# A change to a kernel

A Trainium2 kernel in Tile for eight cores. Each change is traced through the code before it is run; then its result is given, and at the end why.

## The inputs

From the reference program:

~~~python
kernel_name = 'mk_adj_ffn_d1_adj_r2_ac410e'
~~~

The reference program's inputs, by name, type and shape, before any split over the cores:

~~~text
x: bfloat16 [1354, 512]
adj: bfloat16 [1354, 1354]
L0_gnn_weight: bfloat16 [512, 512]
L0_gnn_bias: bfloat16 [512]
L0_ffn_norm_w: bfloat16 [512]
L0_ffn_w_macro: bfloat16 [4, 512]
L0_ffn_w_micro: bfloat16 [4, 2, 512]
L0_ffn_w1: bfloat16 [8, 1024, 512]
L0_ffn_w2: bfloat16 [8, 512, 1024]
~~~

## The kernel

This version passes the check below.

~~~python
import concourse.bass as bass
from concourse import mybir
BF = mybir.dt.bfloat16
F32 = mybir.dt.float32
I32 = mybir.dt.int32
ACT = mybir.ActivationFunctionType
OP = mybir.AluOpType
AX = mybir.AxisListType
ET = mybir.EngineType
G8 = [list(range(8))]
N, D, E, F = 1354, 512, 8, 1024
T, C = 85, 64
TP = 86
JT = [128] * 10 + [74]
EULER = 2.718281828459045
DAS = (384, 256)
LATE = (3, 1)
PCS = ((0,), (1,), (2, 3))
NC = 33
OFF = 172
def first_row(nc, eng, pid):
    row = eng.snap(pid * 170 - ((pid + 1) // 8) * 6)
    return nc.s_assert_within(row, 0, 1184, skip_runtime_bounds_check_because="the core index is 0 to 7")
def input_shard_spec():
    return {}
def kernel(tc, ins, outs):
    nc = tc.nc
    PSUM = bass.MemoryType.PSUM
    with (
        tc.tile_pool(name="sb", bufs=1) as sb,
        tc.tile_pool(name="mm", bufs=4, space=PSUM) as pmm,
        tc.tile_pool(name="mp", bufs=2, space=PSUM) as pmp,
        tc.tile_pool(name="zt", bufs=2, space=PSUM) as pzt,
        tc.manual_schedule(engines={ET.PE, ET.DVE, ET.Activation, ET.Pool, ET.SP}),
    ):
        body(nc, tc, ins, outs, sb, pmm, pmp, pzt)
def body(nc, tc, ins, outs, sb, pmm, pmp, pzt):
    x, adj = ins["x"], ins["adj"]
    wg, bg = ins["L0_gnn_weight"], ins["L0_gnn_bias"]
    nw, wma, wmi = ins["L0_ffn_norm_w"], ins["L0_ffn_w_macro"], ins["L0_ffn_w_micro"]
    w1, w2 = ins["L0_ffn_w1"], ins["L0_ffn_w2"]
    out = outs[0]
    pe, dve, act, pool = nc.tensor, nc.vector, nc.scalar, nc.gpsimd
    def mm():
        return pmm.tile([128, 512], F32, name="mm", tag="mm")
    def tpt():
        return pmm.tile([128, 1024], BF, name="tpt", tag="mm")
    def mpt():
        return pmp.tile([128, 512], F32, name="mp", tag="mp")
    def ztt():
        return pzt.tile([128, 512], F32, name="zt", tag="zt")
    def mat(o, lhsT, rhs, start, stop):
        pe.matmul(o, lhsT=lhsT, rhs=rhs, start=start, stop=stop, skip_group_check=True)
    pact = act.partition_id()
    xa = sb.tile([128, 11, D], BF, name="xa")
    adjr = sb.tile([T, 2, N], BF, name="adjr")
    xo = sb.tile([T, 2, D], BF, name="xo")
    wgs = sb.tile([128, 4, D], BF, name="wgs")
    r13 = sb.tile([13, D], BF, name="r13")
    wb = sb.tile([2, D], BF, name="wb")
    cs = sb.tile([2, 2 * T], BF, name="cs")
    w1n = sb.tile([128, 8, D], BF, name="w1n")
    w2n = sb.tile([128, 4, F], BF, name="w2n")
    def load_x(eng, a, b):
        eng.dma_start(out=xa[:, a:b, :], in_=x[a * 128 : b * 128, :].rearrange("(t p) d -> p t d", p=128))
    load_x(nc.sync, 0, 2)
    load_x(nc.sync, 2, 4)
    pw = nc.sync.snap(nc.sync.partition_id())
    load_x(nc.sync, 8, 10)
    load_x(nc.sync, 6, 8)
    nc.sync.dma_start(out=xa[:74, 10, :], in_=x[1280:1354, :])
    rs_s = first_row(nc, nc.sync, pw)
    nc.sync.dma_start(out=xo[:], in_=x[bass.ds(rs_s, 170), :].rearrange("(p h) d -> p h d", h=2))
    nc.sync.dma_start(out=wgs[:], in_=wg[:, :].rearrange("(k p) d -> p k d", p=128))
    nc.sync.dma_start(out=w1n[:], in_=w1[bass.ds(pw, 1), :, :].rearrange("o (t p) d -> p (o t) d", p=128))
    nc.sync.dma_start(out=w2n[:], in_=w2[bass.ds(pw, 1), :, :].rearrange("o (t p) f -> p (o t) f", p=128))
    rs_a = first_row(nc, act, pact)
    act.dma_start(out=adjr[:], in_=adj[bass.ds(rs_a, 170), :].rearrange("(p h) j -> p h j", h=2))
    load_x(act, 4, 6)
    zero = sb.tile([128, D], BF, name="zero")
    dve.memset(zero[:], 0.0)
    ident = sb.tile([128, 128], BF, name="ident")
    pool.memset(ident[:], 0.0)
    pool.affine_select(out=ident[:], in_=ident[:], compare_op=OP.not_equal, fill=1.0, base=0,
                       pattern=[[-1, 128]], channel_multiplier=1)
    eps5 = sb.tile([128, 1], F32, name="eps5")
    pool.memset(eps5[:], 1e-5)
    pool.dma_start(out=r13[0:4, :], in_=wma[:, :])
    pool.dma_start(out=r13[4:12, :], in_=wmi[:, :, :].rearrange("g e d -> (g e) d"))
    pool.dma_start(out=r13[12:13, :], in_=nw[:].unsqueeze(0))
    pool.dma_start(out=wb[1:2, :], in_=bg[:].unsqueeze(0))
    eps6 = sb.tile([128, 1], F32, name="eps6")
    pool.memset(eps6[:], 1e-6)
    pool.memset(cs[:], 1.0)
    ones = sb.tile([128, 170], BF, name="ones")
    pool.memset(ones[:], 1.0)
    omean = sb.tile([128, 128], BF, name="omean")
    pool.memset(omean[:], -1.0 / D)
    tri = sb.tile([T, T], BF, name="tri")
    pool.affine_select(out=tri[:], in_=ones[:T, :T], compare_op=OP.is_ge, fill=0.0, base=0,
                       pattern=[[1, T]], channel_multiplier=-1)
    pool.affine_select(out=tri[:], in_=tri[:], compare_op=OP.not_equal, fill=OFF + 1.0, base=0,
                       pattern=[[1, T]], channel_multiplier=-1)
    iot = sb.tile([T, C], BF, name="iot")
    pool.iota(iot[:], pattern=[[1, C]], base=OFF + 1, channel_multiplier=0, allow_small_or_imprecise_dtypes=True)
    tie = sb.tile([T, 4, 4], F32, name="tie")
    pool.memset(tie[:], 0.0)
    pool.affine_select(out=tie[:], in_=tie[:], compare_op=OP.is_gt, fill=1e-37, base=0,
                       pattern=[[1, 4], [-1, 4]], channel_multiplier=0)
    eul = sb.tile([T, 2, 8], F32, name="eul")
    pool.memset(eul[:], EULER)
    wf = [sb.tile([128, 4, NC], F32, name=f"wf{L}") for L in range(2)]
    wxh = [sb.tile([128, 4, NC], BF, name=f"wxh{L}") for L in range(2)]
    wxl = [sb.tile([128, 4, NC], BF, name=f"wxl{L}") for L in range(2)]
    pool.memset(wf[0][:, :, 32:33], -1.0 / D)
    pool.memset(wf[1][:, :, 32:33], 0.0)
    def router_w(L, base):
        g4 = base[:, :, 0:4]
        e2 = base[:, :, 4:12].rearrange("p k (g e) -> p k g e", e=2)
        pool.tensor_tensor(wf[L][:, :, 0:16].rearrange("p k (g h) -> p k g h", g=4), g4.unsqueeze(2).to_broadcast([128, 4, 4, 4]),
                           g4.unsqueeze(3).to_broadcast([128, 4, 4, 4]), OP.subtract)
        pool.tensor_tensor(wf[L][:, :, 16:20], e2[:, :, :, 0], e2[:, :, :, 1], OP.subtract)
        pool.tensor_copy(wf[L][:, :, 20:32], base)
        pool.tensor_copy(wxh[L][:], wf[L][:])
        pool.tensor_tensor(wxl[L][:], wf[L][:], wxh[L][:], OP.subtract)
    warm = sb.tile([128, 1], F32, name="warm")
    act.activation(warm[:], eps5[:], ACT.Sqrt)
    def pe_warm_on(w, n):
        for i in range(n):
            mat(w[:, 64:512], zero[:, 0:128], zero[:, 64:512], False, True)
    def pe_warm(n):
        w = ztt()
        for i in range(n):
            mat(w[:], zero[:, 0:128], zero[:], True, True)
    st = sb.tile([128, 11, 6], F32, name="st")
    mv = sb.tile([128, 11, 2], F32, name="mv")
    acc = sb.tile([128, 11, 2], F32, name="acc")
    junk = sb.tile([128, D], BF, name="junk")
    rst = sb.tile([128, 11], F32, name="rst")
    adjS = sb.tile([128, 11, 2 * T], BF, name="adjS")
    def stats(j):
        P = JT[j]
        dve.bn_stats(st[:P, j, :], xa[:P, j, :])
        dve.bn_aggr(mv[:P, j, :], st[:P, j, :])
    def stats_act(j):
        P = JT[j]
        act.activation(junk[:P, :], xa[:P, j, :], ACT.Identity, scale=1.0 / D, accum_out=acc[:P, j, 0:1])
        act.activation(junk[:P, :], xa[:P, j, :], ACT.Square, scale=D ** -0.5, accum_out=acc[:P, j, 1:2])
    def var_dve(j):
        P = JT[j]
        dve.tensor_tensor(acc[:P, j, 0:1], acc[:P, j, 0:1], acc[:P, j, 0:1], OP.mult)
        dve.tensor_tensor(mv[:P, j, 1:2], acc[:P, j, 1:2], acc[:P, j, 0:1], OP.subtract)
    def sqrt(j0, j1):
        P = JT[j0]
        act.activation(rst[:P, j0:j1], mv[:P, j0:j1, 1], ACT.Sqrt, bias=eps5[:P, :])
    def recip(j0, j1):
        P = JT[j0]
        dve.reciprocal(rst[:P, j0:j1], rst[:P, j0:j1])
    adj_bank = {}
    def adj_tr(t, a, b):
        for j in range(a, b):
            P = JT[j]
            for h in range(2):
                o = ((j - a) * 2 + h) * TP
                adj_bank[j] = t, o - h * TP
                pe.transpose(t[:P, o : o + T], adjr[:, h, j * 128 : j * 128 + P], ident[:T, :T])
    def evac(eng, *js):
        for j in js:
            P = JT[j]
            t, o = adj_bank[j]
            src = t[:P, o : o + 2 * TP].rearrange("p (h t) -> p h t", t=TP)[:, :, 0:T]
            dst = adjS[:P, j, :].rearrange("p (h t) -> p h t", h=2)
            if eng is act:
                act.activation(dst, src, ACT.Identity, scale=rst[:P, j : j + 1])
            else:
                dve.tensor_scalar(dst, src, rst[:P, j : j + 1], None, OP.mult)
    ax = [mm(), mm()]
    def ax_mm(*js):
        for j in js:
            P = JT[j]
            for k in range(4):
                mat(ax[k // 2][:, (k % 2) * 170 : (k % 2) * 170 + 170], xa[:P, j, k * 128 : (k + 1) * 128],
                    adjS[:P, j], j == 0 and k % 2 == 0, j == 7)
    pe_warm(10)
    stats(0)
    stats(1)
    stats(2)
    stats_act(3)
    sqrt(0, 3)
    var_dve(3)
    recip(0, 3)
    adj_tr(pmp.tile([128, 1024], BF, name="at0", tag="mp"), 0, 5)
    adj_tr(pmp.tile([128, 1024], BF, name="at1", tag="mp"), 5, 10)
    adj_tr(tpt(), 10, 11)
    evac(act, 0, 1, 2)
    stats(4)
    stats(5)
    stats_act(9)
    sqrt(3, 6)
    ax_mm(0, 1, 2)
    pe_warm(2)
    xtp = [ztt(), ztt()]
    for db in range(4):
        o = (db % 2) * 170
        for h in range(2):
            mat(xtp[db // 2][:, o + h * T : o + h * T + T], xo[:, h, db * 128 : (db + 1) * 128], ident[:T, :T], db % 2 == 0 and h == 0, False)
    wrT = sb.tile([128, 4, 13], F32, name="wrT")
    wrf = sb.tile([128, 4, 12], F32, name="wrf")
    t = tpt()
    for k in range(4):
        pe.transpose(t[:, k * 14 : k * 14 + 13], r13[:, k * 128 : (k + 1) * 128], ident[:13, :13])
    stats(8)
    recip(3, 6)
    evac(act, 3, 4, 5)
    stats(6)
    var_dve(9)
    dve.tensor_copy(wrT[:], t[:, 0:56].rearrange("p (k c) -> p k c", c=14)[:, :, 0:13])
    pool.tensor_tensor(wrf[:], wrT[:, :, 0:12], wrT[:, :, 12:13].to_broadcast([128, 4, 12]), OP.mult)
    wnh = sb.tile([128, 4, 24], BF, name="wnh")
    pool.tensor_copy(wnh[:, :, 0:12], wrf[:])
    pool.tensor_tensor(wnh[:, :, 12:24], wrf[:], wnh[:, :, 0:12], OP.subtract)
    sqrt(8, 10)
    sqrt(6, 7)
    ax_mm(3, 4, 5)
    stats(10)
    recip(8, 10)
    recip(6, 7)
    evac(act, 8)
    sqrt(10, 11)
    evac(act, 9, 6)
    stats(7)
    sqrt(7, 8)
    wcm = pmp.tile([128, 512], F32, name="wcm", tag="mp")
    for k in range(4):
        mat(wcm[0:1, :], omean[:, 0:1], wgs[:, k, :], k == 0, k == 3)
    wm = pmm.tile([128, 512], F32, name="wm", tag="mm")
    for k in range(4):
        mat(wm[:, 0:24], omean[:], wnh[:, k, :], k == 0, k == 3)
    ax_mm(8, 9, 6)
    recip(10, 11)
    evac(dve, 10)
    recip(7, 8)
    evac(dve, 7)
    ax_mm(10, 7)
    wms = sb.tile([128, 24], F32, name="wms")
    wc = sb.tile([128, 4, 12], F32, name="wc")
    dve.tensor_copy(wms[:], wm[:, 0:24])
    pool.tensor_tensor(wms[:, 0:12], wms[:, 0:12], wms[:, 12:24], OP.add)
    pool.tensor_tensor(wc[:], wrf[:], wms[:, 0:12].unsqueeze(1).to_broadcast([128, 4, 12]), OP.add)
    router_w(0, wc[:])
    router_w(1, wrf[:])
    w1T = sb.tile([128, 4, F], BF, name="w1T")
    w2T = sb.tile([128, 8, D], BF, name="w2T")
    def w_tr(i, t):
        if i < 4:
            for f in range(8):
                pe.transpose(t[:, f * 128 : (f + 1) * 128], w1n[:, f, i * 128 : (i + 1) * 128], ident[:])
        else:
            f0 = 2 * (i - 4)
            for f in range(2):
                for k in range(4):
                    pe.transpose(t[:, f * 512 + k * 128 : f * 512 + (k + 1) * 128],
                                 w2n[:, k, (f0 + f) * 128 : (f0 + f + 1) * 128], ident[:])
    def w_out(i, t, eng):
        f0 = 2 * (i - 4)
        dst = w1T[:, i, :] if i < 4 else w2T[:, f0 : f0 + 2, :].rearrange("p f d -> p (f d)")
        if eng is act:
            act.copy(dst, t[:])
        else:
            eng.tensor_copy(dst, t[:])
    axT = sb.tile([128, 4, 2 * T], BF, name="axT")
    act.copy(axT[:, 0:2, :].rearrange("p k t -> p (k t)"), ax[0][:, 0:340])
    dve.tensor_copy(axT[:, 2:4, :].rearrange("p k t -> p (k t)"), ax[1][:, 0:340])
    act.copy(wb[0:1, :], wcm[0:1, :])
    wt0 = tpt()
    w_tr(0, wt0)
    w_out(0, wt0, act)
    cm = mm()
    for db in range(4):
        o = (db % 2) * 170
        for k in range(4):
            mat(xtp[db // 2][:, o : o + 170], wgs[:, k, db * 128 : (db + 1) * 128], axT[:, k, :], False, False)
        if db == 0:
            for k in range(4):
                mat(cm[0:1, 0:170], ones[:, 0:1], axT[:, k, :], k == 0, k == 3)
            dve.tensor_copy(cs[0:1, :], cm[0:1, 0:170])
        if db % 2:
            for d2 in (db - 1, db):
                o = (d2 % 2) * 170
                mat(xtp[db // 2][:, o : o + 170], wb[:, d2 * 128 : (d2 + 1) * 128], cs[:], False, True)
    sel_st = [dict(), dict()]
    def evac_zT(L, zt):
        s = sel_st[L]
        s["zT"] = sb.tile([128, 4, 2 * T], BF, name=f"zT{L}")
        return s["zT"]
    def logits(L, lg, ks, first, last):
        zT = sel_st[L]["zT"]
        for k in ks:
            for h in range(2):
                for w in (wxh, wxl):
                    mat(lg[:T, h * 64 : h * 64 + NC], zT[:, k, h * T : (h + 1) * T], w[L][:, k, :],
                        first and k == ks[0] and h == 0 and w is wxh, last and k == ks[-1] and w is wxl)
    def select(L, lg, early, after):
        s = sel_st[L]
        lm = s["lm"] = sb.tile([T, 2, 13], F32, name=f"lm{L}")
        df = sb.tile([T, 2, 4, 4], F32, name=f"df{L}")
        rank = sb.tile([T, 2, 4], F32, name=f"rank{L}")
        sel = sb.tile([T, 2, 4, 2], F32, name=f"sel{L}")
        mask = sb.tile([T, 2, 4, 2], BF, name=f"mask{L}")
        lgv = lg[:T, 0:128].rearrange("p (h c) -> p h c", h=2)
        dve.tensor_tensor(df[:], lgv[:, :, 0:16].rearrange("p h (g e) -> p h g e", g=4),
                          tie[:].unsqueeze(1).to_broadcast([T, 2, 4, 4]), OP.is_ge)
        dve.tensor_scalar(sel[:, :, :, 0], lgv[:, :, 16:20], 0.0, None, OP.is_ge)
        dve.tensor_reduce(rank[:], df[:], AX.X, OP.add)
        dve.tensor_scalar(sel[:, :, :, 1], lgv[:, :, 16:20], 0.0, None, OP.is_lt)
        early()
        dve.scalar_tensor_tensor(mask[:], rank[:].unsqueeze(3).to_broadcast([T, 2, 4, 2]), 2.0, sel[:], OP.is_lt, OP.mult)
        dve.tensor_copy(lm[:], lgv[:, :, 20:33])
        mk = mask[:].rearrange("p h g e -> p h (g e)")
        cum = mm()
        mat(cum[:T, 0:8], tri[:], mk[:, 0, :], True, True)
        mat(cum[:T, 8:16], tri[:], mk[:, 1, :], True, False)
        mat(cum[:T, 8:16], ones[:T, :T], mk[:, 0, :], False, True)
        S = sb.tile([T, 2, 4, 8, 16], BF, name=f"S{L}")
        for h in range(2):
            mat(cum[:T, 16:24], ones[:T, :T], mk[:, h, :], h == 0, h == 1)
        s["cnt"] = sb.tile([1, 1], I32, name=f"cnt{L}")
        s["cnts"] = sb.tile([1, 8], I32, name=f"cnts{L}")
        after()
        l = lm[:, :, 0:4]
        m = lm[:, :, 4:12].rearrange("p h (g e) -> p h g e", e=2)
        s.update(l=l, m=m, rank=rank, sel=sel, S=S, cum=cum, mk=mk, pos=cum[:T, 0:16].rearrange("p (h e) -> p h e", h=2))
    def onehot(L, h, eng=dve, s0=0, s1=4):
        s = sel_st[L]
        sh = [T, s1 - s0, 8, 16]
        eng.tensor_tensor(s["S"][:, h, s0:s1], s["pos"][:, h, :].unsqueeze(1).unsqueeze(3).to_broadcast(sh),
                          iot[:].rearrange("p (s c) -> p s c", c=16)[:, s0:s1].unsqueeze(2).to_broadcast(sh), OP.is_equal)
    def dispatch(L, zn, during):
        s = sel_st[L]
        s["zn"] = zn
        s["cums"] = sb.tile([T, 24], F32, name=f"cums{L}")
        dve.tensor_copy(s["cums"][:], s["cum"][:T, 0:24])
        s["over"] = sb.tile([T, 2, 8], F32, name=f"over{L}")
        dve.tensor_reduce(s["cnt"][:], s["cums"][0:1, 16:24], AX.X, OP.max)
        dve.tensor_copy(s["cnts"][:], s["cums"][0:1, 16:24])
        S = s["S"]
        cp = [mm() for k in range(4)]
        comp = [sb.tile([128, 8, len(ks), 4, 16], BF, name=f"comp{L}{i}") for i, ks in enumerate(PCS)]
        recv = [sb.tile([128, 8, len(ks), C], BF, name=f"recv{L}{i}") for i, ks in enumerate(PCS)]
        with tc.collective(replica_groups=G8, shared_outs=[r[:] for r in recv], sems=len(PCS)) as cc:
            for k in range(4):
                mat(cp[k][:], zn[0][:, k * 128 : (k + 1) * 128], S[:, 0].rearrange("p s e c -> p (s e c)"), True, False)
            for k in range(4):
                mat(cp[k][:], zn[1][:, k * 128 : (k + 1) * 128], S[:, 1].rearrange("p s e c -> p (s e c)"), False, True)
            n = []
            for i, ks in enumerate(PCS):
                for kk, k in enumerate(ks):
                    src = cp[k][:].rearrange("p (s e c) -> p e s c", s=4, e=8)
                    nws = wrT[:, k, 12:13]
                    if k % 2:
                        dve.tensor_scalar(comp[i][:, :, kk], src, nws, None, OP.mult)
                    else:
                        act.activation(comp[i][:, :, kk], src, ACT.Identity, scale=nws)
                n.append(cc.remote_dma_broadcast_einops(recv[i][:].rearrange("p r k c -> p r (k c)"),
                                                      comp[i][:].rearrange("p e k s c -> p e (k s c)"),
                                                      remote_sem=cc.sems[i], rearrange="R p S f -> S p R f"))
            for i in range(len(PCS)):
                cc.wait_inc(cc.sems[i], n[i], acquire=[recv[i][:]])
            during()
        return recv
    def weights(L, r):
        s = sel_st[L]
        l, m, rank, sel, S = s["l"], s["m"], s["rank"], s["sel"], s["S"]
        dve.tensor_scalar(s["over"][:].rearrange("p h e -> p (h e)"), s["cums"][:, 0:16], float(OFF + C), None, OP.is_gt)
        mx = sb.tile([T, 2], F32, name=f"mx{L}")
        ex = sb.tile([T, 2, 4], F32, name=f"ex{L}")
        sm = sb.tile([T, 2], F32, name=f"sm{L}")
        um = sb.tile([T, 2, 4], F32, name=f"um{L}")
        ue = sb.tile([T, 2, 4, 2], F32, name=f"ue{L}")
        cw = sb.tile([T, 2, 8], F32, name=f"cw{L}")
        ud = sb.tile([T, 2, 4], F32, name=f"ud{L}")
        rb = lambda n: r.unsqueeze(2).to_broadcast([T, 2, n])
        dve.tensor_reduce(mx[:], l, AX.X, OP.max)
        dve.tensor_reduce(um[:], m, AX.X, OP.max)
        dve.tensor_tensor(ex[:], l, mx[:].unsqueeze(2).to_broadcast([T, 2, 4]), OP.subtract)
        dve.tensor_tensor(ue[:], m, um[:].unsqueeze(3).to_broadcast([T, 2, 4, 2]), OP.subtract)
        dve.tensor_tensor(ex[:], ex[:], rb(4), OP.mult)
        dve.tensor_tensor(ue[:], ue[:], r.unsqueeze(2).unsqueeze(3).to_broadcast([T, 2, 4, 2]), OP.mult)
        pool.tensor_tensor(ex[:], eul[:, :, 0:4], ex[:], OP.pow)
        pool.tensor_tensor(ue[:].rearrange("p h g e -> p h (g e)"), eul[:], ue[:].rearrange("p h g e -> p h (g e)"), OP.pow)
        dve.tensor_reduce(sm[:], ex[:], AX.X, OP.add)
        dve.reciprocal(sm[:], sm[:])
        dve.tensor_tensor(ex[:], ex[:], sm[:].unsqueeze(2).to_broadcast([T, 2, 4]), OP.mult)
        dve.scalar_tensor_tensor(ex[:], rank[:], 2.0, ex[:], OP.is_lt, OP.mult)
        dve.tensor_reduce(sm[:], ex[:], AX.X, OP.add)
        dve.tensor_scalar(sm[:], sm[:], 1e-9, None, OP.add)
        dve.reciprocal(sm[:], sm[:])
        dve.tensor_tensor(ex[:], ex[:], sm[:].unsqueeze(2).to_broadcast([T, 2, 4]), OP.mult)
        dve.tensor_reduce(um[:], ue[:], AX.X, OP.add)
        dve.reciprocal(um[:], um[:])
        dve.tensor_scalar(ud[:], um[:], 1e-9, None, OP.add)
        dve.reciprocal(ud[:], ud[:])
        dve.tensor_tensor(um[:], um[:], ud[:], OP.mult)
        dve.tensor_tensor(ex[:], ex[:], um[:], OP.mult)
        dve.tensor_tensor(cw[:].rearrange("p h (g e) -> p h g e", e=2), ex[:].unsqueeze(3).to_broadcast([T, 2, 4, 2]), sel[:], OP.mult)
        Sw = sb.tile([T, 2, 4, 8, 16], BF, name=f"Sw{L}")
        for h in range(2):
            dve.tensor_tensor(Sw[:, h], S[:, h], cw[:, h, :].unsqueeze(1).unsqueeze(3).to_broadcast([T, 4, 8, 16]), OP.mult)
        s["Sw"], s["cw"] = Sw, cw
    a1T = sb.tile([128, 4, F], BF, name="oa1T")
    a2T = sb.tile([128, 8, D], BF, name="oa2T")
    def overflow(L, acc):
        s = sel_st[L]
        EALL = [ET.PE, ET.DVE, ET.Activation, ET.SP, ET.Pool]
        n = nc.values_load(s["cnt"][0:1, 0:1], engines=[ET.PE, ET.DVE, ET.Activation, ET.SP, ET.Pool],
                           skip_runtime_bounds_check_because="only compared")
        with tc.If(n > C, preferred_fallthrough_block=False):
            cwo = sb.tile([T, 8, 2], F32, name=f"cwo{L}")
            zT = sb.tile([128, 4, 2, T], BF, name=f"ozT{L}")
            a1, a2 = w1n, w2n
            oh = sb.tile([128, 8, 2 * T], BF, name=f"oh{L}")
            oy = sb.tile([T, D], F32, name=f"oy{L}")
            dve.tensor_tensor(cwo[:].rearrange("p e h -> p h e"), s["cw"][:], s["over"][:], OP.mult)
            t = pzt.tile([128, 1024], BF, name="ot", tag="zt")
            for k in range(4):
                for h in range(2):
                    pe.transpose(t[:, (k * 2 + h) * TP : (k * 2 + h) * TP + T], s["zn"][h][:, k * 128 : (k + 1) * 128], ident[:T, :T])
            for k in range(4):
                dve.tensor_scalar(zT[:, k], t[:, k * 2 * TP : (k * 2 + 2) * TP].rearrange("p (h t) -> p h t", t=TP)[:, :, 0:T],
                                  wrT[:, k, 12:13], None, OP.mult)
            with tc.For_i(0, 8) as e:
                ne = nc.values_load(s["cnts"][0:1, bass.ds(e, 1)], engines=EALL, skip_runtime_bounds_check_because="only compared")
                with tc.If(ne > C, preferred_fallthrough_block=False):
                    nc.sync.dma_start(out=a1[:], in_=w1[bass.ds(e, 1), :, :].rearrange("o (t p) d -> p (o t) d", p=128))
                    nc.sync.dma_start(out=a2[:], in_=w2[bass.ds(e, 1), :, :].rearrange("o (t p) f -> p (o t) f", p=128))
                    for k in range(4):
                        t = pzt.tile([128, 1024], BF, name="ot", tag="zt")
                        for f in range(8):
                            pe.transpose(t[:, f * 128 : (f + 1) * 128], a1[:, f, k * 128 : (k + 1) * 128], ident[:])
                        act.copy(a1T[:, k, :], t[:])
                    for f in range(0, 8, 2):
                        t = pzt.tile([128, 1024], BF, name="ot", tag="zt")
                        for i in range(2):
                            for k in range(4):
                                pe.transpose(t[:, i * 512 + k * 128 : i * 512 + (k + 1) * 128], a2[:, k, (f + i) * 128 : (f + i + 1) * 128], ident[:])
                        act.copy(a2T[:, f : f + 2, :].rearrange("p f d -> p (f d)"), t[:])
                    for f in range(8):
                        hp = ztt()
                        for k in range(4):
                            mat(hp[:, 0:170], a1T[:, k, f * 128 : (f + 1) * 128], zT[:, k].rearrange("p h t -> p (h t)"), k == 0, k == 3)
                        act.activation(oh[:, f, :], hp[:, 0:170], ACT.Silu)
                    for h in range(2):
                        yp = mpt()
                        for f in range(8):
                            mat(yp[:T, :], oh[:, f, h * T : (h + 1) * T], a2T[:, f, :], f == 0, f == 7)
                        dve.tensor_scalar(oy[:], yp[:T, :], cwo[:, bass.ds(e, 1), h], None, OP.mult)
                        dve.tensor_tensor(acc[:, h, :], acc[:, h, :], oy[:], OP.add)
    def make_P(L):
        s = sel_st[L]
        Pm = sb.tile([128, 4, 2, T], BF, name=f"Pm{L}")
        t = tpt()
        for ss in range(4):
            for h in range(2):
                o = (ss * 2 + h) * TP
                pe.transpose(t[:, o : o + T], s["Sw"][:, h, ss].rearrange("p e c -> p (e c)"), ident[:T, :T])
        dve.tensor_copy(Pm[:].rearrange("p s h t -> p (s h) t"), t[:, 0 : 8 * TP].rearrange("p (j t) -> p j t", t=TP)[:, :, 0:T])
        s["Pm"] = Pm
    def mlp_h(L, recv, mid):
        hT = sb.tile([128, 8, 4, 8, 16], BF, name=f"hT{L}")
        NB = 4
        def part(f, i, hp):
            for kk, k in enumerate(PCS[i]):
                mat(hp[:], w1T[:, k, f * 128 : (f + 1) * 128], recv[i][:, :, kk, :], k == 0, k == 3)
        def evac(f, hp):
            act.activation(hT[:, f].rearrange("p s r c -> p r s c"), hp[:].rearrange("p (r s c) -> p r s c", r=8, s=4), ACT.Silu)
        hps = [mm() for f in range(NB)]
        for i in range(len(PCS)):
            for f in range(NB):
                part(f, i, hps[f])
                if i == len(PCS) - 1:
                    evac(f, hps[f])
        for f in range(NB, 8):
            hp = mm()
            for i in range(len(PCS)):
                part(f, i, hp)
            evac(f, hp)
            if f == 5:
                mid()
        return hT
    def mlp_y(L, hT, mid, late, more=()):
        DA = DAS[L]
        yr = [sb.tile([128, 4, w], BF, name=f"yr{L}{i}") for i, w in enumerate((DA, D - DA))]
        ys = [sb.tile([128, 4, w], BF, name=f"ys{L}{i}") for i, w in enumerate((DA, D - DA))]
        def pieces(cc):
            n = [0, 0]
            for i, (c0, c1) in enumerate(((0, DA), (DA, D))):
                for s in range(4):
                    yp = mm()
                    for f in range(8):
                        mat(yp[:, 0 : c1 - c0], hT[:, f, s].rearrange("p r c -> p (r c)"), w2T[:, f, c0:c1], f == 0, f == 7)
                    if s % 2:
                        dve.tensor_copy(ys[i][:, s, :], yp[:, 0 : c1 - c0])
                    else:
                        act.copy(ys[i][:, s, :], yp[:, 0 : c1 - c0])
                    if i == 0 and s == 1:
                        mid()
                    if i == 1 and s == LATE[L]:
                        cc.wait_inc(cc.sems[0], n[0], acquire=[yr[0][:]])
                        late(cc, yr, 0)
                n[i] = cc.remote_dma_broadcast_einops(yr[i][:], ys[i][:], remote_sem=cc.sems[i], rearrange="R (S c) s d -> S (R c) s d")
            cc.wait_inc(cc.sems[1], n[1], acquire=[yr[1][:]])
            late(cc, yr, 1)
        with tc.collective(replica_groups=G8, shared_outs=[yr[0][:], yr[1][:], *more], sems=2 + len(more)) as cc:
            pieces(cc)
        return yr
    zT = evac_zT(0, xtp)
    dve.tensor_copy(zT[:, 0:2, :].rearrange("p k t -> p (k t)"), xtp[0][:, 0:340])
    zq = sb.tile([128, 4, 2 * T], BF, name="zq")
    def squares(k0, k1):
        act.activation(zq[:, k0:k1, :], zT[:, k0:k1, :], ACT.Square)
    squares(0, 2)
    act.copy(zT[:, 2:4, :].rearrange("p k t -> p (k t)"), xtp[1][:, 0:340])
    squares(2, 4)
    x1p = pmp.tile([128, 1024], BF, name="x1p", tag="mp")
    lg = mm()
    def x1_tr(ks):
        for k in ks:
            for h in range(2):
                pe.transpose(x1p[:T, h * D + k * 128 : h * D + (k + 1) * 128], zT[:, k, h * T : (h + 1) * T], ident[:])
    def sum_squares():
        sq = mm()
        for h in range(2):
            for k in range(4):
                mat(sq[:T, h : h + 1], zq[:, k, h * T : (h + 1) * T], ones[:, 0:1], k == 0 and h == 0, k == 3)
        return sq
    x1_tr((0, 1))
    logits(0, lg, (0, 1), True, False)
    logits(0, lg, (2, 3), False, True)
    sq = sum_squares()
    x1_tr((2, 3))
    wt = [None, pzt.tile([128, 1024], BF, name="wt1", tag="zt"), pzt.tile([128, 1024], BF, name="wt2", tag="zt"),
          pmp.tile([128, 1024], BF, name="wt3", tag="mp")]
    x1s = sb.tile([T, 2, D], BF, name="x1s")
    m2 = sb.tile([T, 2], F32, name="m20")
    rq = sb.tile([T, 2, 2], F32, name="rq")
    eps11 = sb.tile([T, 1], F32, name="eps11")
    pool.memset(eps11[:], 1e-11)
    nmr = sb.tile([T, 2, 2], F32, name="nmr")
    def early0():
        nm = lg[:T, 0:128].rearrange("p (h c) -> p h c", h=2)[:, :, 32]
        dve.tensor_copy(nmean[:], nm)
        dve.tensor_tensor(m2[:], nmean[:], nmean[:], OP.mult)
        dve.scalar_tensor_tensor(m2[:], sq[:T, 0:2], 1.0 / D, m2[:], OP.mult, OP.subtract)
        act.activation(rq[:, 1, :], m2[:], ACT.Sqrt, scale=1.0 + 1e-6, bias=eps11[:])
    def after0():
        dve.reciprocal(rq[:, 1, :], rq[:, 1, :])
        dve.tensor_tensor(nmr[:, 1, :], rq[:, 1, :], nmean[:], OP.mult)
        for i in range(1, 3):
            w_tr(i, wt[i])
    nmean = sb.tile([T, 2], F32, name="nmean")
    select(0, lg, early0, after0)
    onehot(0, 0)
    rs1, rr = rq[:, 0, :], rq[:, 1, :]
    zn = [sb.tile([T, D], BF, name=f"zn0{h}") for h in range(2)]
    for h in range(2):
        act.activation(zn[h][:], x1p[:T, h * D : (h + 1) * D], ACT.Identity, bias=nmr[:, 1, h : h + 1], scale=rr[:, h : h + 1])
    onehot(0, 1)
    act.activation(rq[:, 0, :], m2[:], ACT.Sqrt, bias=eps5[:T, :])
    w_out(1, wt[1], dve)
    w_out(2, wt[2], act)
    zh = sb.tile([T, 2, D], BF, name="zh")
    mp, ztp = [], []
    def during0():
        act.activation(warm[:], eps5[:], ACT.Silu)
        w_tr(3, wt[3])
        w_out(3, wt[3], dve)
        for i, pl, tg in ((4, pzt, "zt"), (5, pmm, "mm"), (6, pmm, "mm"), (7, pmm, "mm")):
            t = pl.tile([128, 1024], BF, name=f"wt{i}", tag=tg)
            w_tr(i, t)
            w_out(i, t, act if i in (7,) else dve)
        act.copy(x1s[:].rearrange("p h d -> p (h d)"), x1p[:T, :])
        dve.reciprocal(rq[:, 0, :], rq[:, 0, :])
        dve.tensor_tensor(nmr[:, 0, :], rq[:, 0, :], nmean[:], OP.mult)
        dve.tensor_scalar(zh[:, 0, :], x1s[:, 0, :], rs1[:, 0:1], nmr[:, 0, 0:1], OP.mult, OP.add)
        dve.tensor_scalar(zh[:, 1, :], x1s[:, 1, :], rs1[:, 1:2], nmr[:, 0, 1:2], OP.mult, OP.add)
    def mid0():
        mp.extend([mpt(), mpt()])
        ztp.extend([ztt(), ztt()])
        for h in range(2):
            mat(mp[h][:T, :], ident[:T, :T], zh[:, h, :], True, False)
        for db in range(4):
            for h in range(2):
                o = (db % 2) * 170 + h * T
                mat(ztp[db // 2][:, o : o + T], zh[:, h, db * 128 : (db + 1) * 128], ident[:T, :T], db % 2 == 0 and h == 0, False)
    recv = dispatch(0, zn, during0)
    weights(0, rr)
    hT = mlp_h(0, recv, lambda: overflow(0, zh))
    act.activation(warm[:], eps5[:], ACT.Sqrt)
    yr = mlp_y(0, hT, lambda: (mid0(), make_P(0)), lambda cc, yr, i: None)
    Pm = sel_st[0]["Pm"]
    zT = evac_zT(1, ztp)
    lg = mm()
    r1 = sb.tile([T, 2], F32, name="r1")
    nA = DAS[0] // 128
    def mixT(i):
        for db in range(4):
            if (db >= nA) != i:
                continue
            o = (db % 2) * 170
            dl = db - nA if i else db
            for s in range(4):
                mat(ztp[db // 2][:, o : o + 170], yr[i][:, s, dl * 128 : (dl + 1) * 128],
                    Pm[:, s].rearrange("p h t -> p (h t)"), False, s == 3)
        for d2 in range(2):
            ks = [db for db in (2 * d2, 2 * d2 + 1) if (db >= nA) == i]
            if ks:
                o = (ks[0] % 2) * 170
                act.copy(zT[:, ks[0] : ks[-1] + 1, :].rearrange("p k t -> p (k t)"), ztp[d2][:, o : o + 170 * len(ks)])
    def mix(i, h):
        c0, c1 = ((0, DAS[0]), (DAS[0], D))[i]
        for s in range(4):
            mat(mp[h][:T, c0:c1], Pm[:, s, h, :], yr[i][:, s, :], False, s == 3)
    mixT(0)
    squares(0, nA)
    mixT(1)
    squares(nA, 4)
    logits(1, lg, range(0, 4), True, True)
    mix(0, 0)
    sq = ztt()
    for h in range(2):
        for k in range(4):
            mat(sq[:T, h : h + 1], zq[:, k, h * T : (h + 1) * T], ones[:, 0:1], k == 0 and h == 0, k == 3)
    act.activation(r1[:], sq[:T, 0:2], ACT.Sqrt, scale=1.0 / D, bias=eps6[:T, :])
    mix(1, 0)
    zn = [sb.tile([T, D], BF, name=f"zn1{h}") for h in range(2)]
    def znorm(h):
        act.activation(zn[h][:], mp[h][:T, :], ACT.Identity, scale=r1[:, h : h + 1])
    def after1():
        mix(0, 1)
        mix(1, 1)
        dve.reciprocal(r1[:], r1[:])
    select(1, lg, lambda: None, after1)
    znorm(0)
    onehot(1, 0)
    znorm(1)
    onehot(1, 1)
    xz = sb.tile([T, 2, D], F32, name="xz")
    def during1():
        act.activation(warm[:], eps5[:], ACT.Silu)
        pe_warm(3)
        for h in range(2):
            dve.tensor_tensor(xz[:, h, :], mp[h][:T, :], x1s[:, h, :], OP.add)
    recv = dispatch(1, zn, during1)
    weights(1, r1[:])
    overflow(1, xz)
    hT = mlp_h(1, recv, lambda: None)
    cols = ((0, DAS[1]), (DAS[1], D))
    ob = [sb.tile([T, 2, c1 - c0], BF, name=f"ob{c0}") for c0, c1 in cols]
    og = [sb.tile([T, 8, 2, cols[0][1]], BF, name="og0")] + [sb.tile([T, 8, D - DAS[1]], BF, name=f"og1{h}") for h in range(2)]
    def tail(cc, yr, i):
        c0, c1 = cols[i]
        Pm = sel_st[1]["Pm"]
        for h in range(2):
            mo = mpt()
            for s in range(4):
                mat(mo[:T, 0 : c1 - c0], Pm[:, s, h, :], yr[i][:, s, :], s == 0, s == 3)
            dve.tensor_tensor(ob[i][:, h, :], mo[:T, 0 : c1 - c0], xz[:, h, c0:c1], OP.add)
            if i == 1:
                n = cc.remote_dma_broadcast_einops(og[1 + h][:], ob[i][:, h, :], remote_sem=cc.sems[3 + h], repeat="R p d -> S p R d")
                cc.wait_inc(cc.sems[3 + h], n, acquire=[og[1 + h][:]])
        if i == 0:
            n = cc.remote_dma_broadcast_einops(og[0][:], ob[0][:], remote_sem=cc.sems[2], repeat="R p h d -> S p R h d")
            cc.wait_inc(cc.sems[2], n, acquire=[og[0][:]])
    mlp_y(1, hT, lambda: make_P(1), tail, [g[:] for g in og])
    many = out[0:1190, :].rearrange("(b p h) d -> h p b d", b=7, h=2)
    rest = out[1190:1354, :].rearrange("(p h) d -> p h d", h=2)
    c0, c1 = cols[0]
    nc.sync.dma_start(out=many[0, :, :, c0:c1], in_=og[0][:, 0:7, 0, :])
    act.dma_start(out=many[1, :, :, c0:c1], in_=og[0][:, 0:7, 1, :])
    nc.sync.dma_start(out=rest[:, :, c0:c1], in_=og[0][3:T, 7])
    c0, c1 = cols[1]
    for h in range(2):
        e = (act, nc.sync)[h]
        e.dma_start(out=many[h, :, :, c0:c1], in_=og[1 + h][:, 0:7, :])
        e.dma_start(out=rest[:, h, c0:c1], in_=og[1 + h][3:T, 7, :])
~~~

## The check

Each version is built for the chip and then run in the instruction-level simulator with its race detector on. The run must end, and the outputs must be finite and agree with the reference within bounds. A version can fail by a data race, a semaphore race, a deadlock, NaN or inf, wrong values, a read of memory that it has not written, or a refusal by the build. The simulator fills memory that was never written with NaN and refuses most reads of bytes that still belong to an earlier tile. Tile gives a tile its slot at its first write; tiles of one tag take their slots in the order in which the code first writes them, while other ready work may be reordered; a deadlock over slots is found when the kernel is built.

## Change 1, to the kernel above

~~~diff
--- before.py
+++ after.py
@@ -335,14 +335,16 @@
         sh = [T, s1 - s0, 8, 16]
         eng.tensor_tensor(s["S"][:, h, s0:s1], s["pos"][:, h, :].unsqueeze(1).unsqueeze(3).to_broadcast(sh),
                           iot[:].rearrange("p (s c) -> p s c", c=16)[:, s0:s1].unsqueeze(2).to_broadcast(sh), OP.is_equal)
-    def dispatch(L, zn, during):
-        s = sel_st[L]
-        s["zn"] = zn
+    def counts(L):
+        s = sel_st[L]
         s["cums"] = sb.tile([T, 24], F32, name=f"cums{L}")
         dve.tensor_copy(s["cums"][:], s["cum"][:T, 0:24])
         s["over"] = sb.tile([T, 2, 8], F32, name=f"over{L}")
         dve.tensor_reduce(s["cnt"][:], s["cums"][0:1, 16:24], AX.X, OP.max)
         dve.tensor_copy(s["cnts"][:], s["cums"][0:1, 16:24])
+    def dispatch(L, zn, during):
+        s = sel_st[L]
+        s["zn"] = zn
         S = s["S"]
         cp = [mm() for k in range(4)]
         comp = [sb.tile([128, 8, len(ks), 4, 16], BF, name=f"comp{L}{i}") for i, ks in enumerate(PCS)]
@@ -533,11 +535,15 @@
             for k in range(4):
                 mat(sq[:T, h : h + 1], zq[:, k, h * T : (h + 1) * T], ones[:, 0:1], k == 0 and h == 0, k == 3)
         return sq
+    wrm = mm()
     x1_tr((0, 1))
     logits(0, lg, (0, 1), True, False)
+    pe_warm_on(wrm, 1)
     logits(0, lg, (2, 3), False, True)
+    pe_warm_on(wrm, 1)
     sq = sum_squares()
     x1_tr((2, 3))
+    pe_warm_on(wrm, 2)
     wt = [None, pzt.tile([128, 1024], BF, name="wt1", tag="zt"), pzt.tile([128, 1024], BF, name="wt2", tag="zt"),
           pmp.tile([128, 1024], BF, name="wt3", tag="mp")]
     x1s = sb.tile([T, 2, D], BF, name="x1s")
@@ -565,6 +571,7 @@
     for h in range(2):
         act.activation(zn[h][:], x1p[:T, h * D : (h + 1) * D], ACT.Identity, bias=nmr[:, 1, h : h + 1], scale=rr[:, h : h + 1])
     onehot(0, 1)
+    counts(0)
     act.activation(rq[:, 0, :], m2[:], ACT.Sqrt, bias=eps5[:T, :])
     w_out(1, wt[1], dve)
     w_out(2, wt[2], act)
@@ -644,6 +651,7 @@
     onehot(1, 0)
     znorm(1)
     onehot(1, 1)
+    counts(1)
     xz = sb.tile([T, 2, D], F32, name="xz")
     def during1():
         act.activation(warm[:], eps5[:], ACT.Silu)
~~~

### Trace

1. The hunks in order:
   - Hunk 1 splits `dispatch`: `counts(L)` now holds the `cums`, `over`, `cnt` and `cnts` lines, and `dispatch` keeps `s["zn"]` and the collective.
   - Hunk 2 adds `wrm = mm()`, tag "mm" (4 banks), and four matmuls through `pe_warm_on` into `wrm[:, 64:512]`, between logits, sums and transposes.
   - Hunk 3 calls `counts(0)` after `onehot(0, 1)`.
   - Hunk 4 calls `counts(1)` after `onehot(1, 1)`.

2. Names moved by hunk 1: who writes them, and before which read? `select` creates `s["cnt"]`, `s["cnts"]` and `s["cum"]`, and runs before both calls. `counts` creates `s["cums"]` and `s["over"]`. `weights` reads `cums` and writes `over`, and `overflow` reads `cnt`, `cnts` and `over`; both run after `dispatch`. Each layer calls `counts` exactly once, so no key is missing or made twice.

3. Are the bytes of `cum[:T, 0:24]` written? Columns 0:8 and 8:16 come from `tri` and `ones`, and 16:24 from the two-matmul loop. A later `start=True` clears bits but not data, and each accumulating pair is consecutive in its columns, so the sums survive. `dve.tensor_copy(s["cums"][:], ...)` is one PSUM input on VectorE, which is legal. The reduce reads partition 0 of `cums` from SBUF.

4. The move on VectorE: formerly `w_out(1, wt[1], dve)` preceded the copies; now the copies come first. They depend on `cum` only, which is already complete for `onehot`. For layer 1 the former neighbours were `onehot(1, 1)` and `dispatch`, with no VectorE work between them, so that order is unchanged.

5. Slots of tag "mm" around hunk 2. `lg` is first written by `logits(0, lg, (0, 1), ...)`, then `wrm`, then `sq`, then `cum`: four tiles in four slots. The earlier `ax[0]`, `ax[1]`, `wt0` and `cm` are all released by the `axT` copies, `w_out(0, ...)` and the `cs` copy, none of which waits on these four. So `cum` gets the fourth bank without waiting.

6. Next come `cp[0]` to `cp[3]`, needing all four. `wrm` ends with its last matmul, `sq` with `early0`, `lg` with the `lm` copy, and `cum` with `onehot(0, 1)` and `counts(0)`. All are issued before the collective's matmuls and none waits on `cp`. No cycle over slots arises. `wt5` to `wt7` follow `cp` as before.

7. Operand check for the new matmul: `zero[:, 0:128]` stationary and `zero[:, 64:512]` moving, 448 columns, output 448 fp32 within one 2 KiB bank. `zero` is fully memset. The shapes are legal.

8. The flags: `mat(w[:, 64:512], ..., False, True)` has no start, and no other matmul ever starts `wrm`. What do the bits hold? The Trainium skill's PSUM page says that such a matmul adds where the bit is set, overwrites where it is clear, and that the bits belong to physical PSUM. `ax[0]` and `ax[1]` set columns 0:340; `wm` set 0:24; transposes of bf16 clear the bank. If `wrm` follows an `ax` bank, columns 64:340 become old sum plus zero, and 340:512 are overwritten with zero.

9. Does that reach anything? No instruction reads `wrm`; only PE writes it. The old `ax` values are finite sums, so the add makes no NaN. The next tile there is a `cp`, whose first matmul is `mat(cp[k][:], ..., True, False)`, which clears the bank's bits and overwrites all 512 columns. Correct values are therefore safe.

10. Could the addition count as a read of an earlier tile's bytes? It happens inside PSUM and no instruction names those bytes as an input. Whether the simulator's ownership rule extends to it cannot be settled from the printed lines; this stays the open risk.

11. Collisions: `wrm` has its own bank, so no VectorE or ScalarE access meets it. `sq` and `lg` keep theirs, and no start in `wrm` touches their bits.

12. Weighing: the count move is ordered by data and the slots suffice. The riskiest access is the unstarted accumulate into `wrm`; its result is never read, and `cp`'s `start=True` closes its effect on later tiles. The forecast is a pass, with a refused stale accumulate as the main alternative.

Verdict before the run: it passes the check (chance of passing: 62 in 100).

### Result

The version read memory that it had not written, or went out of bounds.

~~~text
concourse.bass_interp.WorkerFailure: Worker process crashed during simulation: 1 (exit code 1), 2 (exit code 1), 3 (exit code 1), 4 (exit code 1), 5 (exit code 1), 6 (exit code 1), 7 (exit code 1), 8 (exit code 1)
Worker 1 raised RuntimeError: Attempt to read data for psum tensor mm_415 (id: 17) accessed memory that's potentially conflicting with
- mm_183 (line 45, id: 2)
(The other workers' errors are in this exception's `raised`, and on stderr.)
~~~

## Trying a fix

Steps 8 and 10 named this risk. mm_415 is likely `wrm`: its unstarted matmul adds where bits are set, so it reads bytes belonging to mm_183, an earlier tile from `mm()`, line 45. `pe_warm_on` must overwrite; a start there covers all four calls, and only `wrm` uses it.

~~~diff
--- before.py
+++ after.py
@@ -128,5 +128,5 @@
     def pe_warm_on(w, n):
         for i in range(n):
-            mat(w[:, 64:512], zero[:, 0:128], zero[:, 64:512], False, True)
+            mat(w[:, 64:512], zero[:, 0:128], zero[:, 64:512], True, True)
     def pe_warm(n):
         w = ztt()
~~~

With start set, each of the four matmuls clears the written-bits of the bank of `wrm` and overwrites columns 64:512, so no older bytes enter a sum. The bank holds no other live tile, and `lg`, `sq` and `cum` keep theirs. The four tiles are released before the matmuls into `cp` need all slots. A fault hidden behind the first, in the moved counts or in the slots, remains possible but looks unlikely. Chance of passing: 91 in 100.

The patched version passed the check.

The pass confirms that starting `wrm` removes the refused read; the patched version was not run on a chip. "likely `wrm`" can be firmer: counting PSUM `tile()` calls from 1, id 17 is `wrm` and id 2 is `ax[1]`. "all four calls" should read all four matmuls: `pe_warm_on` is called three times, with 1, 1 and 2 matmuls. The patch cures the fault and gives up neither the four matmuls nor the move of the counts. A start on the first matmul alone would do by the code; no run tested that or the moved counts alone.

## Why change 1 failed

The check as printed refuses a read of bytes that still belong to an earlier tile, and the refusal shows that an accumulate counts as such a read. In the bank of `ax[1]` the stale part was columns 64:340.

On a chip the old sums plus zero would land in a tile that no instruction reads, and each `cp` bank is restarted by `True, False` before use. So by the code and that page only the checker objects; not run on a chip. In the first passing kernel `pe_warm_on` is defined but never called.

The trace in hindsight. Step 10 went wrong. It says "no instruction names those bytes as an input" and leaves the ownership rule as something that "cannot be settled from the printed lines". Step 8 already held the facts, and an accumulate needs the old value whether or not an operand names it. Joined with the check as printed, they give the failure.

Step 9 is sound about values, but asked whether the result could be wrong, which is not what the check refuses. Step 12 inherited the error by ranking the refused accumulate as only an alternative. The moves of `counts`, cleared in steps 2 to 4, stay in the patched version untouched by the repair. The trace named no second fault.

To carry over. When an added PSUM matmul has `start` False, find the matmul that started that same tile; without one, wherever an earlier tile left written-bits set on bytes that still belong to it, it reads that tile's bytes, and the simulator refuses this even if the result is never used.
